# A change to a kernel

A Trainium2 kernel in Tile for eight cores. Each change is traced through the code before it is run; then its result is given, and at the end why.

## The inputs

From the reference program:

~~~python
kernel_name = 'mk_seq_preln_d1_jaxref_r8_5cc6df'
_drawn_inputs = setup_float32
def setup_float32(seed: int=0):
    np.random.seed(seed)
    _w = jnp.asarray
    def _L0_attn_setup():
        import jax, jax.numpy as jnp
        import numpy as np
        HEADS = 16
        DIM_HEAD = 64
        ROT_DIM = 32
        SCALE = DIM_HEAD ** (-0.5)
        def _rope(x):
            n = x.shape[2]
            inv_freq = 1.0 / 10000.0 ** (jnp.arange(0, ROT_DIM, 2, dtype=jnp.float32) / ROT_DIM)
            ang = jnp.arange(n, dtype=jnp.float32)[:, None] * inv_freq[None, :]
            cos, sin = (jnp.cos(ang), jnp.sin(ang))
            x_rot, x_pass = (x[..., :ROT_DIM], x[..., ROT_DIM:])
            x1 = x_rot[..., 0::2]
            x2 = x_rot[..., 1::2]
            y1 = x1 * cos - x2 * sin
            y2 = x2 * cos + x1 * sin
            y = jnp.stack([y1, y2], axis=-1).reshape(x_rot.shape)
            return jnp.concatenate([y, x_pass], axis=-1)
        key = jax.random.key(0)
        ks = jax.random.split(key, 5)
        b, n, d = (4, 256, 128)
        inner = HEADS * DIM_HEAD
        return {'queries': jax.random.normal(ks[0], (b, n, d), jnp.float32), 'Wq': jax.random.normal(ks[1], (d, inner), jnp.float32) * d ** (-0.5), 'Wkv': jax.random.normal(ks[2], (d, 2 * inner), jnp.float32) * d ** (-0.5), 'Wout': jax.random.normal(ks[3], (inner, d), jnp.float32) * inner ** (-0.5), 'bout': jnp.zeros((d,), jnp.float32)}
    _L0_attn_in = _L0_attn_setup()
    def _L0_ffn_setup():
        import jax, jax.numpy as jnp
        import numpy as np
        D_MODEL, D_FF, RANK = (128, 512, 32)
        B, S = (4, 512)
        key = jax.random.key(0)
        ks = jax.random.split(key, 7)
        return {'x': jax.random.normal(ks[0], (B, S, D_MODEL), dtype=jnp.float32), 'U1': jax.random.normal(ks[1], (D_MODEL, RANK), dtype=jnp.float32) * 0.02, 'V1': jax.random.normal(ks[2], (RANK, D_FF), dtype=jnp.float32) * 0.02, 'b1': jnp.zeros((D_FF,), dtype=jnp.float32), 'U2': jax.random.normal(ks[3], (D_FF, RANK), dtype=jnp.float32) * 0.02, 'V2': jax.random.normal(ks[4], (RANK, D_MODEL), dtype=jnp.float32) * 0.02, 'b2': jnp.zeros((D_MODEL,), dtype=jnp.float32)}
    _L0_ffn_in = _L0_ffn_setup()
    _d = {'L0_attn_queries': _L0_attn_in['queries'], 'L0_attn_Wq': _L0_attn_in['Wq'], 'L0_attn_Wkv': _L0_attn_in['Wkv'], 'L0_attn_Wout': _L0_attn_in['Wout'], 'L0_attn_bout': _L0_attn_in['bout'], 'L0_ffn_U1': _L0_ffn_in['U1'], 'L0_ffn_V1': _L0_ffn_in['V1'], 'L0_ffn_b1': _L0_ffn_in['b1'], 'L0_ffn_U2': _L0_ffn_in['U2'], 'L0_ffn_V2': _L0_ffn_in['V2'], 'L0_ffn_b2': _L0_ffn_in['b2']}
    _x0 = _d['L0_attn_queries']
    _d['L0_attn_queries'] = jax.random.normal(jax.random.fold_in(jax.random.key(0), 1), (4, 1024, 128), dtype=_x0.dtype)
    del _x0
    return _d
def setup_float32(seed=0):
    import zlib
    import numpy as np
    out = dict(_drawn_inputs(seed))
    spreads = {'L0_attn_bout': (0.0, 0.1), 'L0_ffn_b1': (0.0, 0.8), 'L0_ffn_b2': (0.0, 0.336)}
    factors = {'L0_ffn_U1': 8.0, 'L0_ffn_V1': 8.0, 'L0_ffn_U2': 8.0, 'L0_ffn_V2': 8.0}
    for name, (base, spread) in spreads.items():
        noise = np.random.default_rng([zlib.crc32(name.encode()), seed]).standard_normal(out[name].shape)
        drawn = base * np.exp(spread * noise) if base else spread * noise
        out[name] = jnp.asarray(drawn.astype(out[name].dtype))
    for name, factor in factors.items():
        out[name] = (out[name] * factor).astype(out[name].dtype)
    return out
def setup_inputs():
    return {k: jnp.asarray(v).astype(jnp.bfloat16) for k, v in setup_float32(0).items()}
~~~

## The kernel

This version passes the check below. Parts that the changes do not touch are left out, as marked.

~~~python
import ml_dtypes
import numpy as np
import concourse.bass as bass
from concourse import mybir
from concourse.libnrt import (
    CoreAddress,
    get_dma_mask_from_physical,
    logical_to_physical_core_id,
)
A = mybir.AluOpType
F = mybir.ActivationFunctionType
ET = mybir.EngineType
BF = mybir.dt.bfloat16
F32 = mybir.dt.float32
SCALE = 0.125
PLAN = """
S8 S9 V0.1 E8 CV0.1 P1.3 S10 E9 CP1.3 S11 A0.0 T1_1.0 A0.1 P1.2 E10 A0.2 A0.3 CP1.2 A0.4 A0.5 A0.6 E11 S12
T1_1.3 T1_1.2 A0.7 P1.1 T2_1.0 R0 E12 S13 N0 S14 CP1.1 A1.0 T3_1.0 A1.1 A1.2 E13 T2_1.3 A1.3 O0 A1.4 A1.5
T3_1.3 A1.6 A1.7 OC0 E14 S15 R1 S16 N1 V1.0 E15 A2.0 A2.1 CV1.0 A2.2 A2.3 A2.4 A2.5 A2.6 T2_1.2 E16 A2.7 O1
T2_1.1 R2 S17 OC1 S18 N2 E17 T3_1.2 V1.1 A3.0 CV1.1 S19 E18 A3.1 P2.0 A3.2 A3.3 E19 CP2.0 S20 A3.4 T1_1.1 A3.5
O2 E20 A3.6 A3.7 T3_1.1 OC2 S21 R3 S22 N3 E21 P2.3 T1_2.0 A4.0 XB CP2.3 S23 E22 S24 A4.1 O3 A4.2 E23 A4.3 OC3
A4.4 T2_2.0 A4.5 A4.6 A4.7 P2.2 R4 E24 S25 N4 T3_2.0 S26 CP2.2 A5.0 E25 A5.1 A5.2 T1_2.3 A5.3 O4 A5.4 T2_2.3
# ... lines 23 to 38 left out
ON_DVE = ((1, 3), (1, 2))
EPS = 1e-5
def input_shard_spec():
    return {"L0_attn_queries": (("core_a", "core_b"), "hbm", None)}
def _rope_tables():
    p = np.arange(128)
    d = p % 64
    inv = 1.0 / 10000.0 ** (np.arange(0, 32, 2, dtype=np.float64) / 32)
    freq = np.where(d < 32, inv[np.minimum(d // 2, 15)], 0.0)
    sign = np.where(d < 32, np.where(d % 2 == 0, -1.0, 1.0), 0.0)
    tab = np.zeros((2, 128, 4, 2, 256), np.float64)
    for hf in range(2):
        pos = np.zeros(1024)
        for slot in range(8):
            half, n = hf if slot < 4 else (1 - hf), slot % 4
            lane = np.arange(128)
            row = n // 2 * 256 + 2 * lane + n % 2
            pos[slot * 128 : slot * 128 + 128] = half * 512 + row
        ang = freq[:, None] * pos[None, :]
        tab[hf, :, :, 0] = np.cos(ang).reshape(128, 4, 256)
        tab[hf, :, :, 1] = (np.sin(ang) * sign[:, None]).reshape(128, 4, 256)
    return tab.reshape(2 * 128, 2048).astype(ml_dtypes.bfloat16)
def _route(arm, rank):
    logical = arm.logical - arm.logical % 8 + rank
    phys = logical_to_physical_core_id(logical, arm.node_id_4)
    to = CoreAddress.from_physical(phys)
    return dict(
        pid=to.pnc,
        routing_id=to.rid,
        dma_engine_mask=get_dma_mask_from_physical(arm.pa.phys, phys),
    )
def kernel(tc, ins, outs):
    nc = tc.nc
    x_d = ins["L0_attn_queries"][:].rearrange("b n d -> (b n) d")
    wq_d, wkv_d, wo_d = ins["L0_attn_Wq"], ins["L0_attn_Wkv"], ins["L0_attn_Wout"]
    out_d = outs[0][:].rearrange("b n d -> (b n) d")
    tab_d = nc.inline_tensor(_rope_tables(), name="rope_tab")
    idn_d = nc.inline_tensor(np.eye(128).astype(ml_dtypes.bfloat16), name="idn_tab")
    from contextlib import ExitStack
    with ExitStack() as st:
# ... lines 79 to 85 left out
        def T(shape, dt, name):
            return one.tile(shape, dt, name=name)
        xs = T([128, 4, 128], BF, "xs")
        tab01 = [T([128, 2, 256], BF, f"tab0{c}") for c in range(2)]
        tab = T([128, 4, 2, 256], BF, "tab")
# ... lines 91 to 109 left out
        xn = T([128, 4, 128], BF, "xn")
        xnT = T([128, 1024], BF, "xnT")
        QT = [T([128, 1024], BF, f"QT{j}") for j in range(4)]
        KT = [T([128, 1024], BF, f"KT{j}") for j in range(4)]
        V = [T([128, 8, 2, 65], BF, f"V{j}") for j in range(4)]
        o_sb = T([128, 8, 512], BF, "o_sb")
        OT = T([128, 4, 1024], BF, "OT")
        rs = T([128, 18, 4], F32, "rs")
        part = [T([128, 2, 128], F32, f"part{i}") for i in range(2)]
        recv = [T([128, 2, 128], F32, f"recv{i}") for i in range(2)]
        xb = T([128, 4, 128], F32, "xb")
        xr = T([128, 4, 128], F32, "xr")
        x2 = T([128, 4, 128], F32, "x2")
        W1 = T([128, 512], BF, "W1")
        W2 = T([128, 4, 128], BF, "W2")
        u1T = T([32, 128], BF, "u1T")
        u2T = T([32, 512], BF, "u2T")
        st2 = T([128, 4, 6], F32, "st2")
        mv2 = T([128, 4, 2], F32, "mv2")
        rstd2 = T([128, 4], F32, "rstd2")
        xn2 = T([128, 4, 128], BF, "xn2")
        xn2T = T([128, 512], BF, "xn2T")
        HT = [T([128, 4, n], BF, f"HT{n}_{c}") for c, n in enumerate((256, 128, 128))]
        land = [T([128, 8, 256 + 2 * c], BF, f"land{c}") for c in range(2)]
        xall = T([128, 8, 512], BF, "xall")
        safe = T([128, 18, 4], F32, "safe")
        safe_row, who = T([128, 1], F32, "safe_row"), T([128, 1], BF, "who")
        flag = T([1, 1], mybir.dt.int32, "flag")
        for s, eng in enumerate((nc.sync, nc.scalar)):
            eng.dma_start(
                out=xs[:, 2 * s : 2 * s + 2, :],
                in_=x_d[256 * s : 256 * s + 256, :].rearrange("(p n) d -> p n d", n=2),
            )
        nc.sync.dma_start(out=idn[:], in_=idn_d[:, :])
        nc.scalar.preload_act_table_set("natural_log_exp_and_others")
        sp_pid = nc.sync.partition_id()
        sp_hf = sp_pid % 2
        a_pid = nc.scalar.partition_id()
        a_hf = a_pid % 2
        nc.scalar.dma_start(out=wk0[:], in_=wkv_d[:, bass.ds(a_hf * 512, 128)])
        nc.sync.dma_start(out=wq0[:], in_=wq_d[:, bass.ds(sp_hf * 512, 128)])
        tab_rs = tab_d[bass.ds(sp_hf * 128, 128), :].rearrange("p (c a b) -> p c a b", c=4, a=2)
        for c in range(2):
            nc.sync.dma_start(out=tab01[c][:], in_=tab_rs[:, c, :, :])
        nc.sync.dma_start(out=tab[:], in_=tab_rs)
        nc.sync.dma_start(out=wv[:], in_=wkv_d[:, bass.ds(sp_hf * 512 + 1024, 512)])
        nc.sync.dma_start(out=wk[:], in_=wkv_d[:, bass.ds(sp_hf * 512 + 128, 384)])
        nc.sync.dma_start(out=wq[:], in_=wq_d[:, bass.ds(sp_hf * 512 + 128, 384)])
        nc.sync.dma_start(out=bo[:], in_=ins["L0_attn_bout"][:].partition_broadcast(128))
        nc.sync.dma_start(
            out=wo[:], in_=wo_d[bass.ds(sp_hf * 512, 512), :].rearrange("(j p) d -> p j d", p=128)
        )
        nc.sync.dma_start(out=u1[:], in_=ins["L0_ffn_U1"][:, :])
        nc.sync.dma_start(out=v1[:], in_=ins["L0_ffn_V1"][:, :])
        nc.sync.dma_start(out=u2[:], in_=ins["L0_ffn_U2"][:, :].rearrange("(t p) r -> p t r", p=128))
        nc.sync.dma_start(out=v2[:], in_=ins["L0_ffn_V2"][:, :])
        man = st.enter_context(
            tc.manual_schedule(engines={ET.PE, ET.Activation, ET.DVE, ET.Pool})
        )
        cc = cs.enter_context(
            tc.collective(
                replica_groups=[list(range(8))],
                shared_outs=[t[:] for t in recv + land] + [xnT[:, 512:1024], xall[:]],
                sems=8,
            )
        )
        nc.vector.memset(warm[:], 0.0)
        nc.vector.memset(eps[:], EPS)
        nc.vector.memset(ones[:], 1.0)
        nc.vector.memset(mhalf[:], -0.5)
        nc.vector.memset(b1[:], 0.0)
        nc.vector.memset(b2[:], 0.0)
        nc.sync.dma_start(out=b1[0:1, :], in_=ins["L0_ffn_b1"][:].rearrange("(a f) -> a f", a=1))
        nc.sync.dma_start(out=b2[0:1, :], in_=ins["L0_ffn_b2"][:].rearrange("(a f) -> a f", a=1))
        def m_tile(shape=(128, 512), dt=F32):
            return psM.tile(list(shape), dt, name="M")
        def b_tile(bank, shape, dt=F32):
            return psT.tile(list(shape), dt, name=f"bank{bank}", offset=2048 * bank)
        wt = b_tile(4, (128, 512))
        def keep_warm(bank, times):
            for _ in range(times):
                nc.tensor.matmul(bank, warm[:, 0:128], warm[:], start=True, stop=True)
        keep_warm(wt[:], 8)
        def ln_stats(src, stat, mvt, lo, hi):
            for n in range(lo, hi):
                nc.vector.bn_stats(stat[:, n, :], src[:, n, :])
            for n in range(lo, hi):
                nc.vector.bn_aggr(mvt[:, n, :], stat[:, n, :])
        def ln_rstd(mvt, rst, lo, hi, eng=nc.vector):
            eng.tensor_scalar(out=rst[:, lo:hi], in0=mvt[:, lo:hi, 1], scalar1=EPS, scalar2=None, op0=A.add)
            nc.gpsimd.tensor_tensor(out=rst[:, lo:hi], in0=rst[:, lo:hi], in1=mhalf[:, 0 : hi - lo], op=A.pow)
        def ln_apply(src, mvt, rst, dst, lo, hi, eng=nc.vector):
            for n in range(lo, hi):
                eng.tensor_scalar(
                    out=dst[:, n, :],
                    in0=src[:, n, :],
                    scalar1=mvt[:, n, 0:1],
                    scalar2=rst[:, n : n + 1],
                    op0=A.subtract,
                    op1=A.mult,
                )
        def transpose2(src, lo, out):
            for i in range(2):
                nc.tensor.transpose(out[:, i * 128 : i * 128 + 128], src[:, lo + i, :], idn[:])
        def cols(c, n=256):
            return slice(c * n, c * n + n)
        def proj2(w, ws, c, a, b):
            nc.tensor.matmul(a, w[:], xnT[:, cols(c)], start=True, stop=True)
            nc.tensor.matmul(b, ws[:], xnT[:, cols(c)], start=True, stop=True)
        def rope_psum(a, b, dst, c, eng=nc.vector):
            t1 = wrk.tile([128, 256], BF, name="t1")
            t2 = wrk.tile([128, 256], BF, name="t2")
            nc.vector.tensor_tensor(out=t1[:], in0=a, in1=tab[:, c, 0, :], op=A.mult)
            nc.vector.tensor_tensor(out=t2[:], in0=b, in1=tab[:, c, 1, :], op=A.mult)
            eng.tensor_tensor(out=dst[:, cols(c)], in0=t1[:], in1=t2[:], op=A.add)
        held = {}
        def qk_project(j, i):
            held["m"] = m = m_tile()
            w = (wk, wq)[i % 2]
            nc.tensor.matmul(
                m[:], w[:, (j - 1) * 128 : j * 128], xnT[:, cols(i // 2, 512)], start=True, stop=True
            )
        def qk_evacuate(j, i):
            r, sw, t1 = (wrk.tile([128, 2, 256], BF, name=n) for n in ("raw", "swp", "t1w"))
            held["qk", j, i] = r, sw, t1
            nc.vector.tensor_copy(r[:].rearrange("p a n -> p (a n)"), held["m"][:])
            rv, sv = (t[:].rearrange("(c t) a n -> t c (a n)", t=2) for t in (r, sw))
            for t in range(2):
                nc.sync.dma_start(out=sv[t], in_=rv[1 - t])
        def qk_rotate(j, i, step, eng=nc.gpsimd):
            r, sw, t1 = held["qk", j, i][:3]
            half = i // 2
            tb = tab[:, 2 * half : 2 * half + 2, :, :]
            if step == 1:
                nc.vector.tensor_tensor(out=t1[:], in0=r[:], in1=tb[:, :, 0, :], op=A.mult)
            elif step == 2:
                t2 = wrk.tile([128, 2, 256], BF, name="t2w")
                held["qk", j, i] = r, sw, t1, t2
                eng.tensor_tensor(out=t2[:], in0=sw[:], in1=tb[:, :, 1, :], op=A.mult)
            else:
                dst = (KT[j], QT[j])[i % 2][:, cols(half, 512)].rearrange("p (a n) -> p a n", a=2)
                eng.tensor_tensor(out=dst, in0=t1[:], in1=held["qk", j, i][3][:], op=A.add)
        def v_project(j, c):
            held["m"] = m = psA.tile([128, 512], F32, name="acc") if j == 0 else m_tile()
            for i in range(4):
                kt = c * 4 + i
                nc.tensor.matmul(
                    m[:, i * 128 : i * 128 + 128],
                    xnT[:, kt * 128 : kt * 128 + 128],
                    wv[:, j * 128 : j * 128 + 128],
                    start=True,
                    stop=True,
                )
        def v_evacuate(j, c):
            nc.vector.tensor_copy(
                V[j][:, 4 * c : 4 * c + 4, :, 0:64],
                held["m"][:].rearrange("p (t h d) -> p t h d", t=4, h=2),
            )
# ... lines 268 to 280 left out
        def unit(u):
            return units[u]
        def column(n, i, h):
            sub = 0
            if unit(groups[n][0][0])[2] == 1:
                i, sub = divmod(i, 2)
            return 512 * h + 256 * i + 128 * sub
        def s_tile(n):
            return psT.tile([128, 4, 256], F32, name="S", offset=4096 * ((n + 2) % 3))
        def emit_S(n, s=None):
            s = S_tiles[n] = s or s_tile(n)
            flat = s[:].rearrange("p a b -> p (a b)")
            for i, (u, kt) in enumerate(groups[n]):
                j, q0, nq = unit(u)
                for h in range(2):
                    lo = column(n, i, h)
                    nc.tensor.matmul(
                        flat[:, lo : lo + nq * 128],
                        KT[j][h * 64 : h * 64 + 64, kt * 128 : kt * 128 + 128],
                        QT[j][h * 64 : h * 64 + 64, q0 * 128 : (q0 + nq) * 128],
                        start=True,
                        stop=True,
                    )
        def emit_exp(n):
            s = S_tiles.pop(n)
            p = P_tiles[n] = ppp.tile([128, 1024], BF, name="P")
            nc.scalar.activation(p[:], s[:].rearrange("p a b -> p (a b)"), F.Exp, scale=SCALE)
        def acc_view(u):
            nq = unit(u)[2]
            return acc[u][:, 0 : 130 * nq].rearrange("p (h q d) -> p h q d", h=2, q=nq)
# ... lines 311 to 323 left out
        def emit_AV(u, kt):
            j, q0, nq = unit(u)
            if kt == 0:
                acc[u] = b_tile(0, (128, 512)) if u == 17 else psA.tile([128, 512], F32, name="acc")
# ... lines 328 to 340 left out
        def o_cols(u):
            j, q0, nq = unit(u)
            return [o_sb[:, q0 + q, j * 128 : j * 128 + 128] for q in range(nq)]
        def turn(src, m):
            for i, t in enumerate(src):
                nc.tensor.transpose(m[:, i * 128 : i * 128 + 128], t, idn[:])
        def copy_OT(m, u):
            j, q0, nq = unit(u)
            nc.vector.tensor_copy(OT[:, j, q0 * 128 : (q0 + nq) * 128], m)
        def y_matmuls(out, q, js):
            for j in js:
                nc.tensor.matmul(
                    out, OT[:, j, q * 128 : q * 128 + 128], wo[:, j, :], start=(j == 0), stop=(j == 3)
                )
        def y_evacuate(q0):
            m = held["m"]
            if q0 >= 4:
                nc.vector.tensor_copy(part[q0 // 2 - 2][:], m[:])
            else:
                nc.vector.tensor_tensor(out=x2[:, 0:2, :], in0=m[:], in1=xr[:, 0:2, :], op=A.add)
        def w12_product(i):
            if i == 0:
                m = m_tile((32, 640), BF)
                turn([u1[:]] + [u2[:, t, :] for t in range(4)], m)
            elif i == 1:
                m = m_tile()
                nc.tensor.matmul(m[:], u1T[:], v1[:], start=True, stop=True)
            else:
                m = m_tile((128, 4, 128))
                for t in range(4):
                    nc.tensor.matmul(m[:, t, :], u2T[:, t * 128 : t * 128 + 128], v2[:], start=True, stop=True)
            held["m"] = m
        def w12_evacuate(i):
            m = held["m"]
            if i == 0:
                nc.vector.tensor_copy(u1T[:], m[:, 0:128])
                nc.vector.tensor_copy(u2T[:], m[:, 128:640])
            else:
                nc.vector.tensor_copy((W1, W2)[i - 1][:], m[:])
        piece = [(0, 2), (2, 1), (3, 1)]
        def ffn_apply(i):
            lo, n = piece[i]
            ln_apply(x2, mv2, rstd2, xn2, lo, lo + n)
        def ffn_eps(i):
            lo, n = piece[i]
            nc.vector.tensor_scalar(
                out=rstd2[:, lo : lo + n], in0=mv2[:, lo : lo + n, 1], scalar1=EPS, scalar2=None, op0=A.add
            )
        def ffn_pow(i):
            lo, n = piece[i]
            sl = rstd2[:, lo : lo + n]
            nc.gpsimd.tensor_tensor(out=sl, in0=sl, in1=mhalf[:, 0:n], op=A.pow)
        def ffn_turn(i, m):
            lo, n = piece[i]
            turn([xn2[:, lo + k, :] for k in range(n)], m)
        def ffn_copy(i, m):
            lo, n = piece[i]
            nc.vector.tensor_copy(xn2T[:, lo * 128 : (lo + n) * 128], m)
        def ffn_bias(i, up, t0, first=True):
            for t in range(2):
                nc.tensor.matmul(
                    up[:, t, :],
                    b1[:, (t0 + t) * 128 : (t0 + t + 1) * 128],
                    ones[:, 0 : piece[i][1] * 128],
                    start=(first and t == 0),
                    stop=False,
                    skip_group_check=True,
                )
        def ffn_up(i, up, t0):
            lo, n = piece[i]
            for t in range(2):
                nc.tensor.matmul(
                    up[:, t, :],
                    W1[:, (t0 + t) * 128 : (t0 + t + 1) * 128],
                    xn2T[:, lo * 128 : (lo + n) * 128],
                    start=False,
                    stop=True,
                    skip_group_check=True,
                )
        def ffn_gelu(i, up, t0):
            nc.scalar.activation(HT[i][:, t0 : t0 + 2, :], up, F.Gelu_apprx_tanh)
        def ffn_down_first(m, ts):
            for q in range(2):
                if 0 in ts:
                    nc.tensor.matmul(
                        m[:, q, :], ones[:, 0:128], b2[:], start=(q == 0), stop=False, skip_group_check=True
                    )
                for t in ts:
                    nc.tensor.matmul(
                        m[:, q, :],
                        HT[0][:, t, q * 128 : q * 128 + 128],
                        W2[:, t, :],
                        start=False,
                        stop=(t == 3),
                        skip_group_check=True,
                    )
        def ffn_down(i, m, ts):
            for t in ts:
                nc.tensor.matmul(m[:], HT[i][:, t, :], W2[:, t, :], start=False, stop=(t == 3), skip_group_check=True)
        def down_bias(m):
            nc.tensor.matmul(m[:], ones[:, 0:128], b2[:], start=True, stop=False, skip_group_check=True)
        def ffn_land(i, m):
            nc.vector.tensor_tensor(
                out=land[1][:, 0, (i - 1) * 128 : i * 128], in0=m[:], in1=x2[:, 1 + i, :], op=A.add
            )
        def check_sums(step):
            if step == 0:
                nc.vector.tensor_scalar(out=safe[:], in0=rs[:], scalar1=1e-25, scalar2=None, op0=A.is_ge)
            elif step == 1:
                nc.vector.scalar_tensor_tensor(
                    out=safe[:], in0=rs[:], scalar=1e20, in1=safe[:], op0=A.is_le, op1=A.mult
                )
            elif step == 2:
                nc.vector.tensor_reduce(
                    out=safe_row[:],
                    in_=safe[:].rearrange("p a b -> p (a b)"),
                    axis=mybir.AxisListType.X,
                    op=A.min,
                )
            else:
                nc.vector.tensor_scalar(
                    out=land[1][:, 0, 256:257], in0=safe_row[:], scalar1=-1.0, scalar2=1.0, op0=A.mult, op1=A.add
                )
        def proj_k(c, warmth=0):
            k = m_tile()
            keep_warm(k[:], warmth)
            proj2(wk0, wk0s, c, k[:, 0:256], k[:, 256:512])
            return k[:, 0:256], k[:, 256:512], c
        def proj_q(c):
            q = psA.tile([128, 512], F32, name="acc")
            proj2(wq0, wq0s, c, q[:, 0:256], q[:, 256:512])
            return q[:, 0:256], q[:, 256:512], c
        def proj_kq(c, order):
            k, q = m_tile(), psA.tile([128, 512], F32, name="acc")
            k1, q1 = b_tile(2, (128, 256)), b_tile(3, (128, 256))
            parts = [(wk0, k[:, 0:256]), (wk0s, k1[:]), (wq0, q[:, 0:256]), (wq0s, q1[:])]
            for i in order:
                if i is None:
                    nc.tensor.transpose(tp1[:, 128:256], xn[:, 3, :], idn[:])
                else:
                    nc.tensor.matmul(parts[i][1], parts[i][0][:], xnT[:, cols(c)], start=True, stop=True)
            return [p[1] for p in parts[0:2]], [p[1] for p in parts[2:4]]
        def on_act(part):
            t = wrk.tile([128, 256], BF, name="moved")
            nc.scalar.copy(t[:], part)
            return t[:]
        def rope_mult(src, c, i):
            t = wrk.tile([128, 256], BF, name=f"t{i + 1}")
            nc.vector.tensor_tensor(out=t[:], in0=src, in1=tab01[c][:, i, :], op=A.mult)
            return t
        def rope_add(ts, dst, c):
            nc.vector.tensor_tensor(out=dst[:, cols(c)], in0=ts[0][:], in1=ts[1][:], op=A.add)
        for lo in (0, 2):
            ln_stats(xs, stats, mv, lo, lo + 2)
            nc.scalar.activation(rstd[:, lo : lo + 2], mv[:, lo : lo + 2, 1], F.Ln, bias=eps[:])
            nc.scalar.activation(rstd[:, lo : lo + 2], rstd[:, lo : lo + 2], F.Exp, scale=-0.5)
        ln_apply(xs, mv, rstd, xn, 0, 3)
        tp0, tp1 = b_tile(0, (128, 256), BF), b_tile(1, (128, 256), BF)
        transpose2(xn, 0, tp0)
        nc.tensor.transpose(tp1[:, 0:128], xn[:, 2, :], idn[:])
        nc.vector.tensor_copy(xnT[:, cols(0)], tp0[:])
        for ws, w in ((wk0s, wk0), (wq0s, wq0)):
            wv_, wsv = (t[:].rearrange("p (c t) -> p c t", t=2) for t in (w, ws))
            for a in range(2):
                nc.scalar.copy(wsv[:, :, a : a + 1], wv_[:, :, 1 - a : 2 - a])
        ln_apply(xs, mv, rstd, xn, 3, 4)
        k, q = proj_kq(0, (0, 1, None, 3, 2))
        first = s_tile(0)
        keep_warm(first[:, 0:2, :], 3)
        kb, qb = on_act(k[1]), on_act(q[1])
        nc.scalar.copy(xnT[:, cols(1)], tp1[:])
        kt = [rope_mult(k[0], 0, 0)]
        qt = [rope_mult(q[0], 0, 0)]
# ... lines 514 to 516 left out
        rope_add(qt, QT[0], 0)
        for arm in tc.SwitchCoreId([ET.Pool]):
            r = _route(arm, arm.logical % 8 ^ 1)
            for c in range(2):
                cc.remote_dma(xnT[:, cols(2 + c)], xnT[:, cols(c)], remote_sem=cc.sems[c], **r)
            for c in range(2):
                n = bin(r["dma_engine_mask"]).count("1")
                cc.wait_inc(cc.sems[c], n, acquire=[xnT[:, cols(2 + c)]])
        k, q = proj_kq(1, (1, 0, 3, 2))
        kb, qb = on_act(k[1]), on_act(q[1])
# ... lines 527 to 544 left out
        third = s_tile(4)
        keep_warm(third[:, 0:2, :], 1)
        emit_S(4, third)
        rope_psum(*q[:2], QT[0], 2, nc.gpsimd)
        emit_S(5)
        k = proj_k(3, 1)
        rope_psum(*k[:2], KT[0], 3)
        q = proj_q(3)
        rope_psum(*q[:2], QT[0], 3, nc.gpsimd)
        for j in range(4):
            nc.gpsimd.memset(V[j][:, :, :, 64:65], 1.0)
        nc.gpsimd.memset(rs[:], 1.0)
        def exchange(i):
            for arm in tc.SwitchCoreId([ET.Pool]):
                rank = arm.logical % 8
                r = _route(arm, rank ^ 1)
                cc.remote_dma(recv[i][:], part[i][:], remote_sem=cc.sems[2 + i], **r)
                cc.wait_inc(cc.sems[2 + i], bin(r["dma_engine_mask"]).count("1"), acquire=[recv[i][:]])
            sl = slice(2 * i, 2 * i + 2)
            nc.gpsimd.tensor_tensor(out=xr[:, sl, :], in0=xb[:, sl, :], in1=recv[i][:], op=A.add)
        for arm in tc.SwitchCoreId([ET.Pool]):
            rank = arm.logical % 8
            nc.gpsimd.memset(who[:], float(rank == 0))
            if rank:
                cc.remote_dma(
                    xall[:, rank, :],
                    xs[:].rearrange("p n d -> p (n d)"),
                    remote_sem=cc.sems[7],
                    **_route(arm, 0),
                )
                for t in land:
                    nc.gpsimd.memset(t[:], 0.0)
        emit_exp(4)
        emit_exp(5)
        emit_S(6)
        emit_S(7)
        v_project(0, 0)
        v_evacuate(0, 0)
        qk_project(1, 0)
        qk_evacuate(1, 0)
        emit_exp(6)
        emit_exp(7)
        def step_XB():
            for n in range(4):
                nc.gpsimd.tensor_tensor(out=xb[:, n, :], in0=xs[:, n, :], in1=bo[:], op=A.add)
        def hold(key, tile):
            held[key] = tile
            return tile
        def add_x2(i, y):
            nc.vector.tensor_tensor(out=x2[:, 1 + i, :], in0=y[:], in1=xr[:, 1 + i, :], op=A.add)
        def y_half(q0, q):
            if q == 0:
                held["m"] = m_tile((128, 2, 128))
            y_matmuls(held["m"][:, q, :], q0 + q, range(4))
        def stats(n):
            nc.vector.bn_stats(st2[:, n, :], x2[:, n, :])
        def aggr(lo, n):
            for k in range(lo, lo + n):
                nc.vector.bn_aggr(mv2[:, k, :], st2[:, k, :])
        steps = dict(
            XB=step_XB,
            EX0=lambda: exchange(0),
            EX1=lambda: exchange(1),
            YB=lambda: y_matmuls(hold("m", m_tile((128, 128)))[:], 2, range(4)),
            CYB=lambda: add_x2(1, held["m"]),
# ... lines 610 to 626 left out
            H1b=lambda: ffn_bias(0, hold("u1", psA.tile([128, 2, 256], F32, name="acc"))[:], 2),
# ... lines 628 to 635 left out
            YC=lambda: y_matmuls(hold("yC", b_tile(5, (128, 128)))[:], 3, range(3)),
            YD=lambda: y_matmuls(held["yC"][:], 3, [3]),
            CYD=lambda: add_x2(2, held["yC"]),
# ... lines 639 to 642 left out
            X2=lambda: ffn_apply(2),
            U2=lambda: ffn_turn(2, hold("t", b_tile(3, (128, 128), BF))),
            CU2=lambda: ffn_copy(2, held["t"][:]),
            TL=lambda: nc.scalar.preload_act_table_set("gelu_apprx_tanh_and_others"),
            GA0=lambda: ffn_gelu(0, held["u0"][:], 0),
            GA1=lambda: ffn_gelu(0, held["u1"][:], 2),
            GB=lambda: nc.scalar.activation(HT[1][:], held["uB"][:], F.Gelu_apprx_tanh),
            GC0=lambda: ffn_gelu(2, held["uC"][:, 0:2], 0),
            GC1=lambda: ffn_gelu(2, held["uC"][:, 2:4], 2),
            DA0=lambda: ffn_down_first(hold("dA", b_tile(0, (128, 2, 128)))[:], (0, 1)),
            DA1=lambda: ffn_down_first(held["dA"][:], (2, 3)),
            LA=lambda: nc.vector.tensor_tensor(
                out=land[0][:, 0, :].rearrange("p (n d) -> p n d", n=2), in0=held["dA"][:], in1=x2[:, 0:2, :], op=A.add
            ),
            DB=lambda: (down_bias(hold("dB", m_tile((128, 128)))), ffn_down(1, held["dB"], range(4))),
            LB=lambda: ffn_land(1, held["dB"]),
            D0=lambda: down_bias(hold("dC", b_tile(1, (128, 128)))),
            D1=lambda: ffn_down(2, held["dC"], (0, 1)),
            D2=lambda: ffn_down(2, held["dC"], (2, 3)),
            LC=lambda: ffn_land(2, held["dC"]),
        )
        for op in PLAN:
            kind = op.rstrip("0123456789._")
            rest = op[len(kind) :]
            if op in steps:
                steps[op]()
            elif kind == "T":
                step, rest = rest.split("_")
                j, i = map(int, rest.split("."))
                qk_rotate(j, i, int(step), nc.vector if (j, i) in ON_DVE else nc.gpsimd)
            elif "." in rest:
                j, i = map(int, rest.split("."))
# ... lines 675 to 686 left out
            elif op[-1] == "a":
                y_half(int(op[1:-1]), 0)
            elif kind == "Y":
                y_half(int(rest), 1)
            elif kind == "CY":
                y_evacuate(int(rest))
            elif kind == "W":
                w12_product(int(rest))
            elif kind == "CW":
                w12_evacuate(int(rest))
            else:
                check_sums(int(rest))
        sent = [(land[0], slice(0, 256)), (land[1], slice(0, 128)), (land[1], slice(128, 258))]
        for arm in tc.SwitchCoreId([ET.Pool]):
            rank = arm.logical % 8
            if rank:
                for i, (to, sl) in enumerate(sent):
                    cc.remote_dma(to[:, rank, sl], to[:, 0, sl], remote_sem=cc.sems[4 + i], **_route(arm, 0))
            else:
                n = 0
                for src in range(1, 8):
                    phys = logical_to_physical_core_id(arm.logical + src, arm.node_id_4)
                    n += bin(get_dma_mask_from_physical(phys, arm.pa.phys)).count("1")
                cc.wait_inc(cc.sems[7], n, acquire=[xall[:, 1:8, :]])
                for i, (to, sl) in enumerate(sent):
                    cc.wait_inc(cc.sems[4 + i], n, acquire=[to[:, 1:8, sl]])
        ov = out_d.rearrange("(r x) d -> r x d", r=8)
        nc.sync.dma_start(out=ov[:, 0:256, :].rearrange("r (p n) d -> p r (n d)", n=2), in_=land[0][:, :, 0:256])
        for i in range(2):
            nc.sync.dma_start(
                out=ov[:, 256:512, :].rearrange("r (p n) d -> p r n d", n=2)[:, :, i, :],
                in_=land[1][:, :, i * 128 : i * 128 + 128],
            )
        cs.close()
        total = psM.tile([1, 8], F32, name="M")
        nc.tensor.matmul(total[:], who[:], land[1][:, :, 256], start=True, stop=True)
        with nc.allow_low_precision(reason="a sum of eight small integers"):
            nc.vector.tensor_reduce(out=flag[:], in_=total[:], axis=mybir.AxisListType.X, op=A.add)
        bad = nc.values_load(flag[:])
        with tc.If(bad != 0, preferred_fallthrough_block=False):
            turns = iter(range(100))
            def f_tile(shape=(128, 1024), dt=F32):
                return psT.tile(list(shape), dt, name="F", offset=4096 * (next(turns) % 3))
            wvj, woj = T([128, 128], BF, "wvj"), T([128, 128], BF, "woj")
            xa, ob = T([128, 8, 128], F32, "xa"), T([128, 8, 128], BF, "ob")
            qc, oc, oT = (T([128, 128], BF, n) for n in ("qc", "oc", "oT"))
            pr, pT = T([128, 1024], BF, "pr"), T([128, 1024], BF, "pT")
            mx, sm = T([128, 2], F32, "mx"), T([128, 2], F32, "sm")
# ... lines 735 to 738 left out
            st8, mv8, rs8 = T([128, 8, 6], F32, "st8"), T([128, 8, 2], F32, "mv8"), T([128, 8], F32, "rs8")
            nc.vector.tensor_copy(xall[:, 0, :], xs[:].rearrange("p n d -> p (n d)"))
            with tc.For_i(0, 8, 2) as core:
                nc.vector.tensor_copy(x8[:].rearrange("p (r n) d -> p r (n d)", r=2), xall[:, bass.ds(core, 2), :])
                ln_stats(x8, st8, mv8, 0, 8)
                ln_rstd(mv8, rs8, 0, 8)
                ln_apply(x8, mv8, rs8, xn8, 0, 8)
                for c in range(4):
                    tp = f_tile((128, 256), BF)
                    transpose2(xn8, 2 * c, tp)
                    nc.vector.tensor_copy(xnT[:, cols(c)], tp[:])
                nc.vector.tensor_tensor(
                    out=xa[:], in0=x8[:], in1=bo[:].unsqueeze(1).to_broadcast([128, 8, 128]), op=A.add
                )
                with tc.For_i(0, 1024, 128) as jc:
                    for w, dram in (
                        (wq0, wq_d[:, bass.ds(jc, 128)]),
                        (wk0, wkv_d[:, bass.ds(jc, 128)]),
                        (wvj, wkv_d[:, bass.ds(jc + 1024, 128)]),
                        (woj, wo_d[bass.ds(jc, 128), :]),
                    ):
                        nc.gpsimd.dma_start(out=w[:], in_=dram)
                    for ws, w in ((wk0s, wk0), (wq0s, wq0)):
                        wv_, wsv = (t[:].rearrange("p (c t) -> p c t", t=2) for t in (w, ws))
# ... lines 763 to 769 left out
                    for c in range(2):
                        m = m_tile()
                        for i in range(4):
                            nc.tensor.matmul(
                                m[:, i * 128 : i * 128 + 128],
                                xnT[:, (4 * c + i) * 128 : (4 * c + i + 1) * 128],
                                wvj[:],
                                start=True,
                                stop=True,
                            )
                        nc.vector.tensor_copy(
                            V[0][:, 4 * c : 4 * c + 4, :, 0:64], m[:].rearrange("p (t h d) -> p t h d", t=4, h=2)
                        )
                    with tc.For_i(0, 8, 1) as qt:
                        nc.vector.tensor_copy(qc[:], QT[0][:, bass.ds(qt * 128, 128)])
                        for h in range(2):
                            hs = slice(h * 64, h * 64 + 64)
                            s = f_tile()
                            for i in range(2):
                                nc.tensor.matmul(
                                    s[:, i * 512 : i * 512 + 512], qc[hs, :], KT[0][hs, cols(i, 512)], start=True, stop=True
                                )
                            nc.vector.tensor_reduce(
                                out=mx[:, h : h + 1], in_=s[:], axis=mybir.AxisListType.X, op=A.max
                            )
                            nc.vector.tensor_scalar(
                                out=mx[:, h : h + 1], in0=mx[:, h : h + 1], scalar1=-SCALE, scalar2=None, op0=A.mult
                            )
                            nc.scalar.activation(pr[:], s[:], F.Exp, bias=mx[:, h : h + 1], scale=SCALE)
# ... lines 799 to 802 left out
                            a = psA.tile([128, 512], F32, name="acc")
# ... lines 804 to 808 left out
                            nc.vector.tensor_scalar(
                                out=oc[:, hs], in0=a[:, 0:64], scalar1=sm[:, h : h + 1], scalar2=None, op0=A.mult
                            )
                        m = m_tile((128, 128), BF)
                        nc.tensor.transpose(m[:], oc[:], idn[:])
                        nc.vector.tensor_copy(oT[:], m[:])
                        y = psA.tile([128, 512], F32, name="acc")
                        nc.tensor.matmul(y[:, 0:128], oT[:], woj[:], start=True, stop=True)
                        xq = xa[:, bass.ds(qt, 1), :].rearrange("p a d -> p (a d)")
                        nc.vector.tensor_tensor(out=xq, in0=y[:, 0:128], in1=xq, op=A.add)
                with tc.For_i(0, 8, 1) as qt:
                    nc.vector.tensor_copy(xc[:], xa[:, bass.ds(qt, 1), :].rearrange("p a d -> p (a d)"))
                    nc.vector.bn_stats(sc[:], xc[:])
                    nc.vector.bn_aggr(mc[:], sc[:])
                    nc.vector.tensor_scalar(out=rc[:], in0=mc[:, 1:2], scalar1=EPS, scalar2=None, op0=A.add)
                    nc.gpsimd.tensor_tensor(out=rc[:], in0=rc[:], in1=mhalf[:, 0:1], op=A.pow)
                    nc.vector.tensor_scalar(
                        out=xh[:], in0=xc[:], scalar1=mc[:, 0:1], scalar2=rc[:], op0=A.subtract, op1=A.mult
                    )
                    m = m_tile((128, 128), BF)
# ... lines 829 to 831 left out
                    for t in range(4):
                        w = slice(t * 128, t * 128 + 128)
                        nc.tensor.matmul(up[:, t, :], b1[:, w], ones[:, 0:128], start=True, stop=False)
                        nc.tensor.matmul(up[:, t, :], W1[:, w], xhT[:], start=False, stop=True)
                    nc.scalar.activation(hc[:], up[:], F.Gelu_apprx_tanh)
                    y = psA.tile([128, 512], F32, name="acc")
                    nc.tensor.matmul(y[:, 0:128], ones[:, 0:128], b2[:], start=True, stop=False)
                    for t in range(4):
                        nc.tensor.matmul(y[:, 0:128], hc[:, t, :], W2[:, t, :], start=False, stop=(t == 3))
                    nc.vector.tensor_tensor(
                        out=ob[:, bass.ds(qt, 1), :].rearrange("p a d -> p (a d)"), in0=y[:, 0:128], in1=xc[:], op=A.add
                    )
                for n in range(4):
                    nc.gpsimd.dma_start(
                        out=out_d[bass.ds(core * 512 + n * 256, 256), :].rearrange("(p n) d -> p n d", n=2),
                        in_=ob[:, 2 * n : 2 * n + 2, :],
                    )
~~~

## The check

Each version is built for the chip and then run in the instruction-level simulator with its race detector on. The run must end, and the outputs must be finite and agree with the reference within bounds. A version can fail by a data race, a semaphore race, a deadlock, NaN or inf, wrong values, a read of memory that it has not written, or a refusal by the build. The simulator fills memory that was never written with NaN and refuses most reads of bytes that still belong to an earlier tile. Tile gives a tile its slot at its first write; tiles of one tag take their slots in the order in which the code first writes them, while other ready work may be reordered; a deadlock over slots is found when the kernel is built.

## Change 1, to the kernel above

~~~diff
--- before.py
+++ after.py
@@ -52,7 +52,7 @@
         for slot in range(8):
             half, n = hf if slot < 4 else (1 - hf), slot % 4
             lane = np.arange(128)
-            row = n // 2 * 256 + 2 * lane + n % 2
+            row = 2 * lane + n if n < 2 else n * 128 + 2 * (lane % 64) + lane // 64
             pos[slot * 128 : slot * 128 + 128] = half * 512 + row
         ang = freq[:, None] * pos[None, :]
         tab[hf, :, :, 0] = np.cos(ang).reshape(128, 4, 256)
@@ -130,15 +130,18 @@
         xn2 = T([128, 4, 128], BF, "xn2")
         xn2T = T([128, 512], BF, "xn2T")
         HT = [T([128, 4, n], BF, f"HT{n}_{c}") for c, n in enumerate((256, 128, 128))]
-        land = [T([128, 8, 256 + 2 * c], BF, f"land{c}") for c in range(2)]
+        landA = T([128, 8, 256], BF, "landA")
+        land = [T([64, 8, 260], BF, f"land{c}") for c in range(2)]
+        mine = [T([128, 132], BF, f"mine{c}") for c in range(2)]
         xall = T([128, 8, 512], BF, "xall")
         safe = T([128, 18, 4], F32, "safe")
         safe_row, who = T([128, 1], F32, "safe_row"), T([128, 1], BF, "who")
         flag = T([1, 1], mybir.dt.int32, "flag")
-        for s, eng in enumerate((nc.sync, nc.scalar)):
-            eng.dma_start(
-                out=xs[:, 2 * s : 2 * s + 2, :],
-                in_=x_d[256 * s : 256 * s + 256, :].rearrange("(p n) d -> p n d", n=2),
+        nc.sync.dma_start(out=xs[:, 0:2, :], in_=x_d[0:256, :].rearrange("(p n) d -> p n d", n=2))
+        for t in range(2):
+            nc.scalar.dma_start(
+                out=xs[64 * t : 64 * t + 64, 2:4, :],
+                in_=x_d[256:512, :].rearrange("(n q t) d -> t q n d", n=2, t=2)[t],
             )
         nc.sync.dma_start(out=idn[:], in_=idn_d[:, :])
         nc.scalar.preload_act_table_set("natural_log_exp_and_others")
@@ -169,7 +172,7 @@
         cc = cs.enter_context(
             tc.collective(
                 replica_groups=[list(range(8))],
-                shared_outs=[t[:] for t in recv + land] + [xnT[:, 512:1024], xall[:]],
+                shared_outs=[t[:] for t in recv + [landA] + land] + [xnT[:, 512:1024], xall[:]],
                 sems=8,
             )
         )
@@ -441,7 +444,7 @@
             nc.tensor.matmul(m[:], ones[:, 0:128], b2[:], start=True, stop=False, skip_group_check=True)
         def ffn_land(i, m):
             nc.vector.tensor_tensor(
-                out=land[1][:, 0, (i - 1) * 128 : i * 128], in0=m[:], in1=x2[:, 1 + i, :], op=A.add
+                out=mine[i - 1][:, 2:130], in0=m[:], in1=x2[:, 1 + i, :], op=A.add
             )
         def check_sums(step):
             if step == 0:
@@ -459,7 +462,12 @@
                 )
             else:
                 nc.vector.tensor_scalar(
-                    out=land[1][:, 0, 256:257], in0=safe_row[:], scalar1=-1.0, scalar2=1.0, op0=A.mult, op1=A.add
+                    out=mine[1][:, 0:132:130],
+                    in0=safe_row[:].to_broadcast([128, 2]),
+                    scalar1=-1.0,
+                    scalar2=1.0,
+                    op0=A.mult,
+                    op1=A.add,
                 )
         def proj_k(c, warmth=0):
             k = m_tile()
@@ -554,6 +562,8 @@
         for j in range(4):
             nc.gpsimd.memset(V[j][:, :, :, 64:65], 1.0)
         nc.gpsimd.memset(rs[:], 1.0)
+        for t in mine:
+            nc.gpsimd.memset(t[:], 0.0)
         def exchange(i):
             for arm in tc.SwitchCoreId([ET.Pool]):
                 rank = arm.logical % 8
@@ -572,8 +582,10 @@
                     remote_sem=cc.sems[7],
                     **_route(arm, 0),
                 )
-                for t in land:
+                for t in [landA] + land:
                     nc.gpsimd.memset(t[:], 0.0)
+            else:
+                nc.gpsimd.memset(land[1][:, 0, :], 0.0)
         emit_exp(4)
         emit_exp(5)
         emit_S(6)
@@ -652,7 +664,7 @@
             DA0=lambda: ffn_down_first(hold("dA", b_tile(0, (128, 2, 128)))[:], (0, 1)),
             DA1=lambda: ffn_down_first(held["dA"][:], (2, 3)),
             LA=lambda: nc.vector.tensor_tensor(
-                out=land[0][:, 0, :].rearrange("p (n d) -> p n d", n=2), in0=held["dA"][:], in1=x2[:, 0:2, :], op=A.add
+                out=landA[:, 0, :].rearrange("p (n d) -> p n d", n=2), in0=held["dA"][:], in1=x2[:, 0:2, :], op=A.add
             ),
             DB=lambda: (down_bias(hold("dB", m_tile((128, 128)))), ffn_down(1, held["dB"], range(4))),
             LB=lambda: ffn_land(1, held["dB"]),
@@ -696,30 +708,47 @@
                 w12_evacuate(int(rest))
             else:
                 check_sums(int(rest))
-        sent = [(land[0], slice(0, 256)), (land[1], slice(0, 128)), (land[1], slice(128, 258))]
         for arm in tc.SwitchCoreId([ET.Pool]):
             rank = arm.logical % 8
             if rank:
-                for i, (to, sl) in enumerate(sent):
-                    cc.remote_dma(to[:, rank, sl], to[:, 0, sl], remote_sem=cc.sems[4 + i], **_route(arm, 0))
+                r = _route(arm, 0)
+                cc.remote_dma(landA[:, rank, :], landA[:, 0, :], remote_sem=cc.sems[4], **r)
+                for c in range(2):
+                    for t in range(2):
+                        cc.remote_dma(
+                            land[c][:, rank, 130 * t : 130 * t + 130],
+                            mine[c][64 * t : 64 * t + 64, 2 * t : 2 * t + 130],
+                            remote_sem=cc.sems[5 + c],
+                            **r,
+                        )
             else:
                 n = 0
                 for src in range(1, 8):
                     phys = logical_to_physical_core_id(arm.logical + src, arm.node_id_4)
                     n += bin(get_dma_mask_from_physical(phys, arm.pa.phys)).count("1")
                 cc.wait_inc(cc.sems[7], n, acquire=[xall[:, 1:8, :]])
-                for i, (to, sl) in enumerate(sent):
-                    cc.wait_inc(cc.sems[4 + i], n, acquire=[to[:, 1:8, sl]])
+                cc.wait_inc(cc.sems[4], n, acquire=[landA[:, 1:8, :]])
+                for c in range(2):
+                    cc.wait_inc(cc.sems[5 + c], 2 * n, acquire=[land[c][:, 1:8, :]])
         ov = out_d.rearrange("(r x) d -> r x d", r=8)
-        nc.sync.dma_start(out=ov[:, 0:256, :].rearrange("r (p n) d -> p r (n d)", n=2), in_=land[0][:, :, 0:256])
-        for i in range(2):
+        nc.sync.dma_start(out=ov[:, 0:256, :].rearrange("r (p n) d -> p r (n d)", n=2), in_=landA[:])
+        for c in range(2):
+            rows = ov[:, 256 + 128 * c : 384 + 128 * c, :]
+            for t in range(2):
+                nc.scalar.dma_start(
+                    out=rows[0].rearrange("(p n) d -> n p d", n=2)[t], in_=mine[c][64 * t : 64 * t + 64, 2:130]
+                )
             nc.sync.dma_start(
-                out=ov[:, 256:512, :].rearrange("r (p n) d -> p r n d", n=2)[:, :, i, :],
-                in_=land[1][:, :, i * 128 : i * 128 + 128],
+                out=rows[1:8].rearrange("r (p n) d -> p r (n d)", n=2), in_=land[c][:, 1:8, 2:258]
             )
         cs.close()
         total = psM.tile([1, 8], F32, name="M")
-        nc.tensor.matmul(total[:], who[:], land[1][:, :, 256], start=True, stop=True)
+        for i, (w, flags) in enumerate(
+            ((who, mine[1][:, 0:132:130]), (who[0:64], land[1][:, :, 0]), (who[0:64], land[1][:, :, 258]))
+        ):
+            nc.tensor.matmul(
+                total[:, 0 : flags.shape[1]], w[:], flags, start=(i == 0), stop=(i == 2), skip_group_check=True
+            )
         with nc.allow_low_precision(reason="a sum of eight small integers"):
             nc.vector.tensor_reduce(out=flag[:], in_=total[:], axis=mybir.AxisListType.X, op=A.add)
         bad = nc.values_load(flag[:])
@@ -841,8 +870,15 @@
                     nc.vector.tensor_tensor(
                         out=ob[:, bass.ds(qt, 1), :].rearrange("p a d -> p (a d)"), in0=y[:, 0:128], in1=xc[:], op=A.add
                     )
-                for n in range(4):
+                for n in range(0, 4, 2):
                     nc.gpsimd.dma_start(
                         out=out_d[bass.ds(core * 512 + n * 256, 256), :].rearrange("(p n) d -> p n d", n=2),
                         in_=ob[:, 2 * n : 2 * n + 2, :],
                     )
+                    for t in range(2):
+                        nc.gpsimd.dma_start(
+                            out=out_d[bass.ds(core * 512 + n * 256 + 256, 256), :].rearrange(
+                                "(n q t) d -> t q n d", n=2, t=2
+                            )[t],
+                            in_=ob[64 * t : 64 * t + 64, 2 * n + 2 : 2 * n + 4, :],
+                        )
~~~

### Trace

1. The hunks in order.
- `_rope_tables`: row formula for slots 2 and 3.
- Tiles: `land` becomes `landA` [128,8,256], `land[c]` [64,8,260] and `mine[c]` [128,132]; the `xs` load of slots 2:4 becomes two 64-partition DMAs on scalar.
- `shared_outs`: `landA` added.
- `ffn_land` writes `mine[i-1][:, 2:130]`; `check_sums(3)` writes columns 0 and 130 of `mine[1]`.
- Pool memsets: `mine`; `landA` and `land` on ranks 1 to 7; `land[1][:, 0, :]` on rank 0.
- `LA` writes `landA[:, 0, :]`.
- Sends: sems 4, 5, 6, with two sends per sender on 5 and 6; waits n, 2n, 2n.
- Output DMAs split between sync and scalar; `total` becomes three accumulating matmuls.
- Fallback stores take the new row order.

2. Row order. Does the table agree with the load? The source view "(n q t) d -> t q n d", n=2, t=2, q=64, puts row 256 + 128n' + 2q + t on partition 64t+q, slot 2+n'. The table gives n*128 + 2*(lane % 64) + lane // 64. For lane 0, slot 2 both give 256; for lane 64, slot 2 both give 257; for lane 127, slot 3 both give 384 + 126 + 1 = 511. Slots 0 and 1 give 2*lane + n, unchanged. The shapes are [64,2,128] on both sides, and the two loads together cover all 128 partitions.

3. Does anything else depend on the old order? The pair exchange copies `xnT` columns and `part` slot for slot, and both cores use the same lane order. Keys can be permuted within softmax as long as K, V and the rope position permute together; K and V come from `xnT` columns, and the rope position from the table that step 2 compares with the load. Residuals `xb`, `xr`, `x2` are lane-wise. The order returns only at the output.

4. Layout of `mine` and `land`. For t=0 the source is partitions 0:64, columns 0:130, going to `land` columns 0:130: flag at 0, data at 2:130. For t=1 the source is partitions 64:128, columns 2:132, going to 130:260: data at 130:258, flag (column 130) at 258, column 131 at 259. So `land[c][:, r, 2:258]` on partition q is row 2q followed by row 2q+1. The output view "r (p n) d -> p r (n d)" of rows 256+128c onward has shape [64,7,256], as has the input. For c=1, q=63, t=1 the row is 384+127 = 511, which matches step 2.

5. Rank 0's own rows: `rows[0].rearrange("(p n) d -> n p d", n=2)[t]` is [64,128], row 2p+t, from `mine[c][64t:64t+64, 2:130]`. Right lanes. These scalar writes cover r=0 and the sync writes r=1 to 7, so no DRAM bytes overlap. Their wait on the DVE writes of `mine` is generated from the tile dependency, and scalar has no later job that sync or Pool needs in order to get there.

6. Is every byte written before its read? `mine` columns 1, 131 (and 0, 130 of `mine[0]`) come from `for t in mine: nc.gpsimd.memset(t[:], 0.0)`, well before the PLAN. Data columns come from `LB` and `LC`, flags from `check_sums(3)`, all later than the memset. On rank 0, `land[c][:, 1:8, :]` is filled by 130 + 130 = 260 columns per sender. `land[1][:, 0, :]` is read by two flag matmuls and is filled by the new `else` memset. `land[0][:, 0, :]` has no writer on rank 0; does anything read it? The store starts at 1:8 and the matmuls use `land[1]` only, so nothing does. On other ranks both are zeroed.

7. Could that rank-0 memset collide with arriving remote data? Senders write index `rank` from 1 to 7; the memset touches index 0. Disjoint bytes. The large memsets run only on ranks that receive nothing in `land`.

8. Semaphores. Old: each of 7 senders adds its mask's bit count once, sum n. New on sems 5 and 6: twice per sender, so 2n. With full 16-engine masks that is 224. Could partial completions satisfy 2n early? No: 2n is the sum of all increments on that semaphore, so each engine of each of the 14 sends must have posted. The Trainium skill's DMA page says only the full count proves landing, and this wait asks for the full count. Sem 4 keeps one send and n. Sems 0 to 3 and 7 are untouched, and 5 and 6 serve different c.

9. Does 64 partitions change the increment per send? The DMA page's SWDGE rule posts from all 16 engines whatever the shape; for the masked remote form it does not say. The mask's bit count is the code's own accounting.

10. Flag operand: `mine[1][:, 0:132:130]` selects columns 0 and 130, ceil(132/130) = 2, and `safe_row[:].to_broadcast([128, 2])` has the same shape. VectorE reads fp32 and writes bf16 SBUF, one input; legal. Value 1 - safe_row is 0 or 1 as before.

11. `total`. First matmul: who [128,1], flags [128,2], start, writes columns 0:2. The second is `who[0:64]` with [64,8] and start False: columns 0:2 accumulate, 2:8? The PSUM page says the starting matmul clears bits over the whole bank for the quadrant, so columns 2:8 overwrite rather than add stale data. The third adds everywhere. All 8 columns are written before `tensor_reduce`. K=64 operands both begin at partition 0. On rank 0 its own flags count twice in different columns, and only nonzero matters; on other ranks `who` is 0 and the operands are finite. All writes are from TensorE in order and the DVE read follows by tile dependency.

12. Space: old landing bytes 4096 + 4128 = 8224 per partition; new 4096 + 2*4160 + 2*264 = 12944, growth 4720. The printed fixed tiles come to roughly 100 KiB, far below the 208 KiB usable; the full total cannot be formed with pool lines left out.

13. Fallback: n=0 and 2; for n=2 the base is core*512+512, slots 4,5, then +256 with slots 6,7, split by t as in step 2. Shapes [64,2,128] match. It is skipped when all sums are safe, but must build; the views are the same kinds of slice, rearrange and index as the main path plus a dynamic offset.

14. emit_AV and finish_AV are partly left out; the diff does not alter them. The riskiest access is the two sends per sender into `land[c]` under one semaphore, closed by `cc.wait_inc(cc.sems[5 + c], 2 * n, acquire=[land[c][:, 1:8, :]])`; next comes the read of `land[1][:, 0, :]`, closed by the `else` memset. What remains is builder acceptance of the strided slice and of a send between different partitions, with nothing printed against either. The forecast is a pass.

Verdict before the run: it passes the check (chance of passing: 80 in 100).

### Result

The version passed the check.

## Why change 1 passed

A near version read memory that it had not written, or went out of bounds:

~~~text
concourse.bass_interp.WorkerFailure: Worker process crashed during simulation: 7 (exit code 1), 8 (exit code 1)
Worker 7 raised RuntimeError: Attempt to read data for sbuf tensor landA_175 (id: 69) accessed memory that's partially uninitialized
(The other workers' errors are in this exception's `raised`, and on stderr.)
~~~

From that version to this one:

~~~diff
--- before.py
+++ after.py
@@ -583,5 +583,6 @@
                     **_route(arm, 0),
                 )
-                nc.gpsimd.memset(land[1][:], 0.0)
+                for t in [landA] + land:
+                    nc.gpsimd.memset(t[:], 0.0)
             else:
                 nc.gpsimd.memset(land[1][:, 0, :], 0.0)
~~~

The weakest place is the tail that every core runs. The store `in_=landA[:]` reads all eight slots, and the `rows[1:8]` stores read `land[c][:, 1:8, 2:258]`. Both stand outside the `if rank:` arm, so ranks 1 to 7 execute them too. Remote data for `landA` and `land` goes only to rank 0. On a sender, `LA` writes `landA[:, 0, :]` and nothing fills slots 1 to 7 except the Pool memset.

The line that keeps this right is `for t in [landA] + land:` with `nc.gpsimd.memset(t[:], 0.0)` in the sender arm. The near version had only `nc.gpsimd.memset(land[1][:], 0.0)` there. Worker 7 then stopped on "partially uninitialized" `landA_175`: slot 0 written, the rest not. The store is the reader: it is the only printed read that takes those slots, and the left-out lines, which the change does not touch, cannot name a tile that the change adds. `land[0]` was equally unwritten on senders; no message shown here names it.

On rank 0, slots 1 to 7 arrive under `acquire=`, and the `else` memset fills `land[1][:, 0, :]` for the flag matmuls. The kernel before the change had `for t in land:` over both of its landing tiles. The rule for this store, every byte it reads written first, is the checker's, as the message shows for `landA`.

On a chip. No chip run of this version is shown, and a pass in the simulator leaves that open.

The trace in hindsight. The forecast was right. Step 6 decided it, asking who writes each byte, but it worked through rank 0 and gave senders one clause, "On other ranks both are zeroed", about the two `land` tiles. That the senders store all of `landA`, so that its memset is needed, is never said; step 14 names other lines as riskiest. 

Recounted: row 511, 12944 - 8224 = 4720 bytes. Step 9 rested on the code's own accounting of the mask; the pass settles, for the simulator, the 2n count, the strided flag slice and the cross-partition send that step 14 left open. Step 14 noted left-out lines, without resting on them; it also names `finish_AV`, of which no line is printed.

To carry over. When a landing buffer is split or renamed and only one core receives into it, list the readers that stand outside the rank arms and check that on every other core something writes all the slots they read.
